# A change to a kernel

A Trainium2 kernel in raw Bass. Each change is traced through the code before it is run; then its result is given, and at the end why.

## The inputs

The reference program's inputs, by name, type and shape:

~~~text
x: float32 [128, 128, 2048]
itok_B_0_15: int32 [128]
itok_B_8_3872: int32 [128]
L0_cond_weights: float32 [16, 128, 128]
L1_cond_log_dt: float32 [128]
L1_cond_C: float32 [128, 64, 2]
L1_cond_log_A_real: float32 [128, 64]
L1_cond_A_imag: float32 [128, 64]
L1_cond_D: float32 [128]
~~~

## The kernel

This version passes the check below. Parts that the changes do not touch are left out, as marked.

~~~python
import concourse.bass as bass
from concourse import mybir
from contextlib import ExitStack
B, H, T = 128, 128, 2048
P = 128
N = 64
NCOND = 16
CHUNK = 256
NSEG = 2
SEG = T // NSEG
NCH = SEG // CHUNK
NBLK = SEG // P
BANK = 512
NQ = SEG // BANK
SLOTS = 4
GROUPS = H // SLOTS
AHEAD = 4
ROWS_FIRST = B + AHEAD
SETUP = 2, 4, 19, 20, 28, 29
ROW_GROUPS = (B - AHEAD) // SLOTS
PAD = 1024
PIECE = 256
COPIES = 16
KROW = P + CHUNK
ROUND = 12582912.0
LOG2E = 1.4426950408889634
LN2 = (0.693359375, -2.12194440e-4)
TWO_PI = (6.28125, 1.9350051879882812e-3, 3.019915981956752e-7)
INV_2PI = 0.15915494309189535
SIN_SCALE = 6.283185
EXP_POLY = [1 / 5040, 1 / 720, 1 / 120, 1 / 24, 1 / 6, 0.5, 1.0, 1.0]
HIGH, LOW = 17, 16
NEXP = HIGH + LOW
NTRIG = 2 * NEXP
COL_P1, COL_P2, COL_Q1, COL_Q2 = 0, HIGH, 2 * HIGH, 2 * HIGH + LOW
COL_M, COL_R, COL_DP = NTRIG, NTRIG + 2, NTRIG + 4
NCOL = NTRIG + 5
HS = 16
C_EYE, C_SWAP, C_ONES, C_TAU, C_OFF, C_EXP, C_DELTA = 0, 128, 256, 384, 384 + NTRIG, 384 + 2 * NTRIG, 384 + 2 * NTRIG + NEXP
NCONST = C_DELTA + CHUNK
def s4d_program(nc, x, cond, length, weights, log_dt, c_in, log_a_real, a_imag, d_in, const_in, out):
    fp32, fp32r, int32, uint8 = mybir.dt.float32, mybir.dt.float32r, mybir.dt.int32, mybir.dt.uint8
    ALU = mybir.AluOpType
    ACT = mybir.ActivationFunctionType
    x1_dram = [nc.dram_tensor(f"x1_scratch{i}", (B, H * SEG + PAD), fp32, kind="Internal").ap() for i in range(NSEG)]
    k_dram = nc.dram_tensor("k_scratch", (H, COPIES, 3 * KROW), fp32, kind="Internal").ap()
    b_dram = nc.dram_tensor("b_scratch", (H, P, 4 * P), fp32, kind="Internal").ap()
    edge_dram = nc.dram_tensor("edge_scratch", (H, P, B), fp32, kind="Internal").ap()
    ctx = ExitStack()
    with ctx:
        def sb(name, shape, dt=fp32):
            return ctx.enter_context(nc.sbuf_tensor(name, shape, dt))
        def sem(name):
            return ctx.enter_context(nc.semaphore(name))
        views = ExitStack()
        tile_r = [views.enter_context(nc.sbuf_tensor(f"tile_r{i}", [P, SEG], fp32r)) for i in range(SLOTS)]
# ... lines 57 to 60 left out
        row_x = [sb(f"row_x{i}", [P, SEG]) for i in range(SLOTS)]
# ... lines 62 to 99 left out
        def early(name, shape):
            return set_up.enter_context(nc.sbuf_tensor(name, shape, fp32))
# ... lines 102 to 116 left out
        x_hi = [sb(f"x_hi{i}", [P, SEG], fp32r) for i in range(2)]
        x_lo = [sb(f"x_lo{i}", [P, SEG], fp32r) for i in range(2)]
        w_hi = [sb(f"w_hi{i}", [P, P], fp32r) for i in range(2)]
        w_lo = [sb(f"w_lo{i}", [P, P], fp32r) for i in range(2)]
        bank = [ctx.enter_context(nc.psum_tensor(f"bank{i}", [P, BANK], fp32)) for i in range(8)]
# ... lines 122 to 132 left out
        row_halved = sem("row_halved")
        row_split = sem("row_split")
        row_made = sem("row_made")
# ... lines 136 to 170 left out
        u_ready = sem("u_ready")
        s_made = sem("s_made")
        s_ready = sem("s_ready")
        s_half = sem("s_half")
        s_split = sem("s_split")
        y_made = sem("y_made")
        y_seen = sem("y_seen")
        y_taken = sem("y_taken")
# ... lines 179 to 193 left out
        def row_groups(eng, group, *setup):
            group(0)
            for first, last, share in zip((1,) + SETUP, SETUP + (GROUPS,), setup + (None,)):
                with eng.Fori(first, last) as g:
                    group(g)
                if share:
                    share()
            for g in range(GROUPS, ROWS_FIRST // SLOTS):
                group(g)
        def channel_groups(eng, group):
            group(0, 0, True)
            with eng.Fori(1, ROW_GROUPS - 1) as g:
                group(g, 0, True)
            group(ROW_GROUPS - 1, 0, True)
            for g in range(ROW_GROUPS, GROUPS):
                group(g, 0, False)
            with eng.Fori(GROUPS, NSEG * GROUPS - 1) as g:
                group(g, 1, False)
            group(NSEG * GROUPS - 1, 1, False)
        def later(g, j, seg, d):
            k, gd = g * SLOTS + (j + d), g + (j + d) // SLOTS
            if isinstance(g, int):
                if k >= NSEG * H:
                    return None
                seg = k // H
            return seg, k, gd
        def states_before(seg, k):
            return k * NCH if seg == 0 else k * (NCH - 1) + H
        def splits_before(seg, k):
            return k * (NCH - 1) if seg == 0 else k * NCH - H
        def mats_before(seg, k):
            return k * 2 if seg == 0 else k + H
        def e_before(seg, k):
            return k * 3
        block = ctx.enter_context(nc.Block())
        NSETUP = 7
        @block.sync
        def _(sp):
# ... lines 232 to 239 left out
            sp.dma_start(d_bc[:, :], d_in.rearrange("(a h) -> a h", a=1).to_broadcast([P, H])).then_inc(consts_in, 16)
            def load_row(n, j, seg, b):
                if not (isinstance(n, int) and n < SLOTS):
                    sp.wait_ge(row_made, n * NQ - (SLOTS - 1) * NQ)
                sp.dma_start(row_x[j][:, :], x[bass.ds(b, 1), :, seg * SEG:(seg + 1) * SEG].rearrange("a c t -> (a c) t")).then_inc(x_loaded[j], 16)
            def rows(g, seg):
                for j in range(SLOTS):
                    n = g * SLOTS + j
                    load_row(n, j, seg, n if seg == 0 else n - B)
            def load_x1(seg, k, j, gd):
                if isinstance(k, int) and k % H == 0:
                    for i in range(SLOTS):
                        sp.wait_ge(x1_stored[i], 16 * (B // SLOTS) * (seg + 1))
                if not (isinstance(k, int) and k < SLOTS):
                    sp.wait_ge(x2_stored[j], gd * 16)
                sp.dma_start(tile[j], x1_dram[seg][:, bass.ds(k * SEG - seg * H * SEG, SEG)]).then_inc(x1_loaded[j], 16)
            def store_kernel(k, j):
                i = j % 2
                sp.wait_ge(k_ready, k + 1)
                sp.dma_start(k_dram[bass.ds(k, 1), :, :].rearrange("a s w -> (a s) w"), k_rows[i][:, :, :].rearrange("s n w -> s (n w)")).then_inc(k_stored[i], 16)
            def load_toeplitz(seg, k, j, gd):
                if seg == 0:
                    sp.wait_ge(k_stored[j % 2], gd * 32 + (j // 2 + 1) * 16)
                else:
                    sp.wait_ge(y_made, k * NQ - 3 * NQ)
                row = k_dram[bass.ds(k - seg * H, 1), 0:1, 0:1]
                for n, dst, first in ((1, t_hi[j][:, :].bitcast(fp32), 0), (2, t_lo[j][:, :].bitcast(fp32), 0), (0, toep[j][:, :], P)):
                    skewed = bass.AP(row.tensor, row.offset + (n * KROW + first), [[3 * KROW + P // COPIES, COPIES], [1, P // COPIES], [1, CHUNK - first]])
                    sp.dma_start(dst, skewed).then_inc(toep_loaded[j], 16)
            def store_x2(seg, k, j):
                sp.wait_ge(y_taken, k * NQ + NQ)
                sp.dma_start(out[:, bass.ds(k - seg * H, 1), seg * SEG:(seg + 1) * SEG].rearrange("b a t -> b (a t)"), tile[j]).then_inc(x2_stored[j], 16)
            def load_edge(k, j):
                i = j % 2
                if isinstance(k, int) and k < H + 2:
                    sp.wait_ge(edge_saved[i], 16 * (H // 2))
                else:
                    sp.wait_ge(y_made, k * NQ - NQ)
                sp.dma_start(edge[i][:, :], edge_dram[bass.ds(k - H, 1), :, :].rearrange("a n b -> (a n) b")).then_inc(edge_loaded[i], 16)
            def store_b(k, j):
                sp.wait_ge(b_ready, k + 1)
                sp.dma_start(b_dram[bass.ds(k, 1), :, :].rearrange("a s n -> (a s) n"), b_mat[j][:, :, :, :].bitcast(fp32).rearrange("s h a n -> s (h a n)")).then_inc(b_stored[j], 16)
            def load_b(k, j):
                if isinstance(k, int) and k < H + SLOTS:
                    sp.wait_ge(b_stored[j], 16 * GROUPS)
                sp.wait_ge(y_made, k * NQ - 3 * NQ)
                sp.dma_start(b_mat[j][:, :, :, :].bitcast(fp32).rearrange("s h a n -> s (h a n)"), b_dram[bass.ds(k - H, 1), :, :].rearrange("a s n -> (a s) n")).then_inc(b_loaded[j], 16)
            rows(0, 0)
            with sp.Fori(1, SETUP[-1] + 1) as g:
                rows(g, 0)
            sp.wait_ge(pads_zeroed, 2)
            for k in range(2):
                store_kernel(k, k)
                store_b(k, k)
            with sp.Fori(SETUP[-1] + 1, GROUPS) as g:
                rows(g, 0)
            for g in range(GROUPS, ROWS_FIRST // SLOTS):
                rows(g, 1)
            load_toeplitz(0, 0, 0, 0)
            sp.wait_ge(par_ready, 1)
            for k in range(3):
                load_x1(0, k, k, 0)
            for n in range(ROWS_FIRST, ROWS_FIRST + 3):
                load_row(n, n % SLOTS, 1, n - B)
            def channels(g, seg, with_rows):
                for j in range(SLOTS):
                    k = g * SLOTS + j
                    after, then, third = (later(g, j, seg, d) for d in (1, 2, 3))
                    j1, j2, j3 = ((j + d) % SLOTS for d in (1, 2, 3))
                    if after and after[0] == 0:
                        load_toeplitz(0, k + 1, j1, after[2])
                    if then and then[0] == 1:
                        load_toeplitz(1, k + 2, j2, then[2])
                    if third and third[0] == 1:
                        load_b(k + 3, j3)
                    if with_rows and not (isinstance(g, int) and k + 3 >= B - AHEAD):
                        load_row(k + ROWS_FIRST + 3, j3, 1, k + AHEAD + 3)
                    if after and after[0] == 0 and not (isinstance(k, int) and k == 0):
                        store_b(k + 1, j1)
                    if then and then[0] == 0:
                        store_kernel(k + 2, j2)
                    if third:
                        load_x1(third[0], third[1], j3, third[2])
                    if seg == 0:
                        sp.wait_ge(s_ready, states_before(0, k) + NCH)
                        sp.dma_start(edge_dram[bass.ds(k, 1), :, :].rearrange("a n b -> (a n) b"), edge[j % 2][:, :]).then_inc(edge_saved[j % 2], 16)
                    if then and then[0] == 1:
                        load_edge(k + 2, j2)
                    store_x2(seg, k, j)
            channel_groups(sp, channels)
            for j in range(SLOTS):
                sp.wait_ge(x2_stored[j], 16 * NSEG * GROUPS)
        @block.gpsimd
        def _(pool):
            done = [0]
            def link(ins):
                done[0] += 1
                ins.then_inc(pool_step, 1)
                pool.wait_ge(pool_step, done[0])
            for i in range(2):
                pool.memset(k_rows[i][:, :, CHUNK:KROW], 0.0).then_inc(pads_zeroed, 1)
# ... lines 341 to 344 left out
            def bc(ap, k):
                return ap.unsqueeze(2).to_broadcast([P, HS, k])
# ... lines 347 to 368 left out
            def make_e(seg, k, j):
                if not (isinstance(k, int) and k < SLOTS):
                    pool.wait_ge(y_made, k * NQ - 3 * NQ)
                    pool.wait_ge(e_ready, e_before(seg, k))
                if seg == 0:
# ... lines 374 to 391 left out
            def split_row(m, j):
                i = j % 2
                pool.wait_ge(row_halved, m + 1)
                pool.tensor_tensor(w_lo[i][:, :], w_sel[j][:, :], w_hi[i][:, :].bitcast(fp32), ALU.subtract)
                for at in range(0, SEG, PIECE):
                    cols = slice(at, at + PIECE)
                    last = pool.tensor_tensor(x_lo[i][:, cols], row_x[j][:, cols], x_hi[i][:, cols].bitcast(fp32), ALU.subtract)
                last.then_inc(row_split, 1)
            for m in range(2):
                split_row(m, m)
            def channels(g, with_rows):
                for j in range(SLOTS):
                    make_e(0, g * SLOTS + j, j)
                    if with_rows or j < 2:
                        split_row(g * SLOTS + (j - 2), (j + 2) % SLOTS)
            with pool.Fori(1, ROW_GROUPS) as g:
# ... lines 408 to 414 left out
        def _(act):
            def base_sines():
                act.wait_ge(base_arg, 1)
                nc.scalar.activation(trig_out[:, :, :], trig_arg[:, :, :], ACT.Sin, scale=SIN_SCALE).then_inc(base_trig, 1)
            def pick_w(n, j):
                if isinstance(n, int) and n == 0:
                    act.wait_ge(w_ready, 1)
                if not (isinstance(n, int) and n < SLOTS):
                    act.wait_ge(row_made, n * NQ - (SLOTS - 1) * NQ)
                which = act.value_load(cond_sb[0:1, bass.ds(n, 1)], min_val=0, max_val=NCOND - 1)
                nc.scalar.activation(w_sel[j][:, :], w_all[:, bass.ds(which, 1), :].rearrange("c k d -> c (k d)"), ACT.Copy).then_inc(w_picked, 1)
            def halve_x(m, j, q):
                i, n, cols = j % 2, m + ROWS_FIRST, slice(q * BANK, (q + 1) * BANK)
                if q == 0:
                    act.wait_ge(x_loaded[j], n * 4 + (16 - j * 4))
                ins = nc.scalar.activation(x_hi[i][:, cols], row_x[j][:, cols], ACT.Copy)
                if q == NQ - 1:
                    ins.then_inc(row_halved, 1)
            def condition_of(m):
                return act.value_load(cond_sb[0:1, bass.ds(m + ROWS_FIRST, 1)], min_val=0, max_val=NCOND - 1)
            def halve_w(m, j, which):
                n = m + ROWS_FIRST
                act.wait_ge(row_made, n * NQ - NQ)
                w = w_all[:, bass.ds(which, 1), :].rearrange("c k d -> c (k d)")
                nc.scalar.activation(w_sel[j][:, :], w, ACT.Copy)
                nc.scalar.activation(w_hi[j % 2][:, :], w, ACT.Copy)
            def take_row(n, j, q, from_bank):
                if q == 0 and not (isinstance(n, int) and n < SLOTS):
                    act.wait_ge(x1_stored[j], n * 4 - j * 4)
                act.wait_ge(row_made, n * NQ + (q + 1))
                nc.scalar.activation(row_y[j][:, q * BANK:(q + 1) * BANK], from_bank[:, :], ACT.Copy).then_inc(row_taken, 1)
            def store_row(n, j, seg, b):
                act.wait_ge(row_taken, n * NQ + NQ)
                act.dma_start(x1_dram[seg][bass.ds(b, 1), 0:H * SEG].rearrange("a (h t) -> (a h) t", t=SEG), row_y[j][:, :]).then_inc(x1_stored[j], 16)
            def rows(g):
                for j in range(SLOTS):
                    n = g * SLOTS + j
                    for q in range(NQ):
                        take_row(n, j, q, bank[(j % 2) * NQ + q])
                        if q == 0:
                            pick_w(n + 2, (j + 2) % SLOTS)
                    if isinstance(g, int) and g >= GROUPS:
                        store_row(n, j, 1, n - B)
                    else:
                        store_row(n, j, 0, n)
            def keep_parameters():
                act.wait_ge(turned_done, 5)
                for n, dst in enumerate((ar_t[:, :], f_t[:, :], table[:, :, COL_M], table[:, :, COL_M + 1])):
                    last = nc.scalar.activation(dst, bank[4][:, n * P:(n + 1) * P], ACT.Copy)
                last.then_inc(turned_kept, 1)
                nc.scalar.activation(ck_all[:, :, 0], bank[5][:, 0:P], ACT.Copy).then_inc(turned_kept, 1)
            def make_sines(half):
                act.wait_ge(sin_arg, H // HS)
                part = table[:, half * (H // 2):(half + 1) * (H // 2), 0:NTRIG]
                nc.scalar.activation(part, part, ACT.Sin, scale=SIN_SCALE).then_inc(sin_done, 1)
            def keep_b(k, j):
                act.wait_ge(gen_made, k + 1)
                act.wait_ge(k_made, k + 1)
                if not (isinstance(k, int) and k < SLOTS):
                    act.wait_ge(b_stored[j], k * 4 - j * 4)
                nc.scalar.activation(b_hi[j], b_part, ACT.Copy).then_inc(b_half, 1)
            def halve_e(seg, k, j):
                act.wait_ge(e_ready, e_before(seg, k) + 3)
                nc.scalar.activation(e_hi[j][:, :], e_mat[j][:, :], ACT.Copy).then_inc(e_half, 1)
            def first_matrices(k):
                for e in ((0, 1), (2,))[k]:
                    halve_e(0, e, e)
                keep_b(k, k)
            act.wait_ge(consts_in, 16 * (NSETUP + 1))
            act.wait_ge(w_in, 32)
            nc.scalar.activation(eye_r[:, :], eye, ACT.Copy).then_inc(eye_made, 1)
            pick_w(0, 0)
            pick_w(1, 1)
            row_groups(act, rows, base_sines, keep_parameters, lambda: make_sines(0), lambda: make_sines(1), lambda: first_matrices(0), lambda: first_matrices(1))
            def keep_u(k, j, q):
                act.wait_ge(u_made, k * NQ + (q + 1))
                blocks = t_bank[q][:, :].rearrange("s (k b) -> s k b", b=B)
                nc.scalar.activation(u_odd[j % 2][:, 2 * q:2 * q + 2, :], blocks[:, 1::2, :], ACT.Copy)
                nc.scalar.activation(u_hi[j % 2][:, 4 * q:4 * q + 4, :], blocks, ACT.Copy).then_inc(u_half, 1)
            def keep_s(seg, k, j, c):
                made = states_before(seg, k) + c
                act.wait_ge(s_made, made)
                if c == NCH and not (isinstance(k, int) and k < 2):
                    act.wait_ge(edge_saved[j % 2], k * 8 - j % 2 * 8)
                dst = edge[j % 2] if c == NCH else state[c]
                nc.scalar.activation(dst[:, :], s_bank[j % 2][:, (c - 1) * P:c * P], ACT.Copy).then_inc(s_ready, 1)
                if c < NCH:
                    act.wait_ge(s_ready, made)
                    nc.scalar.activation(s_hi[c][:, :], state[c][:, :], ACT.Copy).then_inc(s_half, 1)
            def halve_edge(k, j, gd):
                act.wait_ge(edge_loaded[j % 2], gd * 32 + (j // 2 + 1) * 16 - 16 * H // 2)
                act.wait_ge(y_made, k * NQ)
                nc.scalar.activation(s_hi[0][:, :], edge[j % 2][:, :], ACT.Copy).then_inc(s_half, 1)
            for q in range(NQ):
                keep_u(0, 0, q)
            halve_w(0, 0, condition_of(0))
            for q in range(NQ):
                halve_x(0, 0, q)
            def channels(g, seg, with_rows):
                for j in range(SLOTS):
                    k = g * SLOTS + j
                    j1, j2 = (j + 1) % SLOTS, (j + 2) % SLOTS
                    after, then, third = (later(g, j, seg, d) for d in (1, 2, 3))
                    if seg == 1:
                        halve_edge(k, j, g)
                    next_row = with_rows and not (isinstance(g, int) and k + 1 >= B - AHEAD)
                    if next_row:
                        which = condition_of(k + 1)
                    keep_s(seg, k, j, 1)
                    if next_row:
                        halve_w(k + 1, j1, which)
                        halve_x(k + 1, j1, 0)
                    if after:
                        keep_u(k + 1, j1, 0)
                    keep_s(seg, k, j, 2)
                    if after:
                        keep_u(k + 1, j1, 1)
                    keep_s(seg, k, j, 3)
                    if with_rows:
                        take_row(k + ROWS_FIRST, j, 0, row_bank)
                    if next_row:
                        halve_x(k + 1, j1, 1)
                    if then and then[0] == 0:
                        keep_b(k + 2, j2)
                    if third:
                        halve_e(third[0], k + 3, (j + 3) % SLOTS)
                    if seg == 0:
                        keep_s(seg, k, j, NCH)
                    if with_rows:
                        take_row(k + ROWS_FIRST, j, 1, row_bank)
                        store_row(k + ROWS_FIRST, j, 1, k + AHEAD)
            channel_groups(act, channels)
        @block.vector
        def _(dve):
            done = [0]
            def link(ins):
                done[0] += 1
                ins.then_inc(dve_step, 1)
                dve.wait_ge(dve_step, done[0])
            v = nc.vector
# ... lines 555 to 586 left out
            def complex_mult(o_re, o_im, a_re, a_im, b_re, b_im, conj=False):
                link(v.tensor_tensor(w0, a_re, b_re, ALU.mult))
                link(v.tensor_tensor(w1, a_im, b_im, ALU.mult))
                link(v.tensor_tensor(o_re, w0, w1, ALU.add if conj else ALU.subtract))
                link(v.tensor_tensor(w0, a_im, b_re, ALU.mult))
                link(v.tensor_tensor(w1, a_re, b_im, ALU.mult))
                link(v.tensor_tensor(o_im, w0, w1, ALU.subtract if conj else ALU.add))
# ... lines 594 to 618 left out
            dve.sem_inc(decay_done, 1)
            def mats(seg, k, j):
                i, p = j % 2, par[j]
                dve.wait_ge(par_ready, k + 1)
                if seg == 0 and not (isinstance(k, int) and k < 2):
                    dve.wait_ge(gen_made, k - 1)
                if not (isinstance(k, int) and k < 4):
                    dve.wait_ge(y_made, k * NQ - 3 * NQ)
                def pairs(dst, col):
                    return v.tensor_tensor(dst[:, :].rearrange("p (a n) -> p a n", a=2), halves[:, :].unsqueeze(1).to_broadcast([P, 2, N]),
                                           p[:, col:col + 2].unsqueeze(2).to_broadcast([P, 2, N]), ALU.mult)
                pairs(r_mat[j], COL_R).then_inc(mats_ready, 1)
                if seg == 0:
                    pairs(m_mat[i], COL_M).then_inc(mats_ready, 1)
            def keep_k(k, j):
                i = j % 2
                dve.wait_ge(gen_made, k + 1)
                if not (isinstance(k, int) and k < 2):
                    dve.wait_ge(k_stored[i], k * 8 - i * 8)
                v.scalar_tensor_tensor(k_rows[i][:, 0, 0:CHUNK], delta[0:COPIES, CHUNK - 1::-1], par[j][0:COPIES, COL_DP:COL_DP + 1],
                                       k_part[0:COPIES, :], ALU.mult, ALU.add).then_inc(k_made, 1)
            def halve_k(k, j):
                row = k_rows[j % 2]
                dve.wait_ge(k_made, k + 1)
                v.tensor_copy(row[:, 1, 0:CHUNK].bitcast(fp32r), row[:, 0, 0:CHUNK]).then_inc(k_half, 1)
            def split_k(k, j):
                row = k_rows[j % 2]
                dve.wait_ge(k_half, k + 1)
                v.tensor_tensor(row[:, 2, 0:CHUNK].bitcast(fp32r), row[:, 0, 0:CHUNK], row[:, 1, 0:CHUNK], ALU.subtract).then_inc(k_ready, 1)
            def split_b(k, j):
                dve.wait_ge(b_half, k + 1)
                v.tensor_tensor(b_lo[j], b_part, b_hi[j].bitcast(fp32), ALU.subtract).then_inc(b_ready, 1)
            def split_e(k, j):
                dve.wait_ge(e_half, k + 1)
                v.tensor_tensor(e_lo[j][:, :], e_mat[j][:, :], e_hi[j][:, :].bitcast(fp32), ALU.subtract).then_inc(e_split, 1)
            def split_u(k, j, q):
                dve.wait_ge(u_half, k * NQ + (q + 1))
                blocks = slice(4 * q, 4 * q + 4)
                v.tensor_tensor(u_lo[j % 2][:, blocks, :], t_bank[q][:, :].rearrange("s (k b) -> s k b", b=B),
                                u_hi[j % 2][:, blocks, :].bitcast(fp32), ALU.subtract).then_inc(u_ready, 1)
            def split_s(seg, k, j, c):
                dve.wait_ge(s_half, splits_before(seg, k) + (c + seg))
                whole = edge[j % 2] if c == 0 else state[c]
                v.tensor_tensor(s_lo[c][:, :], whole[:, :], s_hi[c][:, :].bitcast(fp32), ALU.subtract).then_inc(s_split, 1)
            def take_y(seg, k, j, q):
                dve.wait_ge(y_made, k * NQ + (q + 1))
                dve.sem_inc(y_seen, 1)
                cols = slice(q * BANK, (q + 1) * BANK)
                v.copy_predicated(tile[j][:, cols], mask[:, seg * SEG + q * BANK:seg * SEG + (q + 1) * BANK], y_bank[q][:, :]).then_inc(y_taken, 1)
            dve.wait_ge(pads_zeroed, 2)
            for k in range(2):
                mats(0, k, k)
                split_e(k, k)
            for k in range(2):
                keep_k(k, k)
                halve_k(k, k)
                split_k(k, k)
                split_b(k, k)
                if k == 0:
                    mats(0, 2, 2)
                    split_e(2, 2)
            for q in range(NQ):
                split_u(0, 0, q)
            def channels(g, seg, with_rows):
                for j in range(SLOTS):
                    k = g * SLOTS + j
                    j1, j2 = (j + 1) % SLOTS, (j + 2) % SLOTS
                    after, then = later(g, j, seg, 1), later(g, j, seg, 2)
                    if seg == 1:
                        split_s(seg, k, j, 0)
                    split_s(seg, k, j, 1)
                    third = later(g, j, seg, 3)
                    if third:
                        mats(third[0], k + 3, (j + 3) % SLOTS)
                    if then and then[0] == 0:
                        keep_k(k + 2, j2)
                    if after:
                        split_u(k + 1, j1, 0)
                    split_s(seg, k, j, 2)
                    if then and then[0] == 0:
                        halve_k(k + 2, j2)
                    if after:
                        split_u(k + 1, j1, 1)
                    if then and then[0] == 0:
                        split_k(k + 2, j2)
                    split_s(seg, k, j, 3)
                    take_y(seg, k, j, 0)
                    if then and then[0] == 0:
                        split_b(k + 2, j2)
                    if third:
                        split_e(k + 3, (j + 3) % SLOTS)
                    take_y(seg, k, j, 1)
            channel_groups(dve, channels)
        @block.tensor
        def _(pe):
            mm = nc.tensor.matmul
            pe.wait_ge(w_in, 32)
            def turn_parameters():
                pe.wait_ge(base_done, 1)
                for n in range(5):
                    nc.tensor.transpose(bank[4 + n // 4][:, (n % 4) * P:(n % 4 + 1) * P], turned[:, n, :], eye).then_inc(turned_done, 1)
            def row_product(n, j, q, to_bank):
                if q == 0:
                    pe.wait_ge(x_loaded[j], n * 4 + (16 - j * 4))
                    pe.wait_ge(w_picked, n + 1)
                if not (isinstance(n, int) and n < 2):
                    pe.wait_ge(row_taken, n * NQ + (q + 1 - 2 * NQ))
                mm(to_bank[:, :], w_sel[j][:, :], row_x[j][:, q * BANK:(q + 1) * BANK], start=True, stop=True).then_inc(row_made, 1)
            def rows(g):
                for j in range(SLOTS):
                    for q in range(NQ):
                        row_product(g * SLOTS + j, j, q, bank[(j % 2) * NQ + q])
            def turn(k, j, q):
                if not (isinstance(k, int) and k == 0):
                    pe.wait_ge(u_ready, k * NQ + (q - 1))
                for n in range(4):
                    at = (4 * q + n) * P
                    ins = nc.tensor.transpose(t_bank[q][:, n * P:(n + 1) * P].bitcast(fp32r), tile_r[j][:, at:at + P], eye_r[:, :])
                ins.then_inc(u_made, 1)
            def make_mats(k, j):
                i = j % 2
                pe.wait_ge(e_ready, e_before(0, k) + 3)
                pe.wait_ge(mats_ready, mats_before(0, k) + 2)
                pe.wait_ge(e_split, k + 1)
                if not (isinstance(k, int) and k == 0):
                    pe.wait_ge(b_ready, k)
                split_mm(k_part, ck[i][:, 0:1].to_broadcast([P, P]), ck[i][:, 1:2].to_broadcast([P, P]), e_hi[j][:, :], e_lo[j][:, :], start=True, stop=True)
                for p in range(2):
                    ins = mm(b_part[:, p, :], e_mat[j][:, p * P:(p + 1) * P], m_mat[i][:, :], start=True, stop=True)
                ins.then_inc(gen_made, 1)
            def split_mm(to, w_hi, w_lo, m_hi, m_lo, start, stop):
                mm(to, w_hi, m_hi, start=start, stop=False, skip_group_check=True)
                mm(to, w_hi, m_lo, start=False, stop=False, skip_group_check=True)
                return mm(to, w_lo, m_hi, start=False, stop=stop, skip_group_check=True)
            def row_in_parts(m, j, q):
                i, cols = j % 2, slice(q * BANK, (q + 1) * BANK)
                if q == 0:
                    pe.wait_ge(row_split, m + 1)
                pe.wait_ge(row_taken, m * NQ + (ROWS_FIRST * NQ + q))
                split_mm(row_bank[:, :], w_hi[i][:, :], w_lo[i][:, :], x_hi[i][:, cols], x_lo[i][:, cols], start=True, stop=True).then_inc(row_made, 1)
            def drive(seg, k, j):
                i, n = j % 2, NCH - seg
                if seg == 0:
                    pe.wait_ge(b_ready, k + 1)
                else:
                    pe.wait_ge(b_loaded[j], k * 4 + (16 - j * 4 - 4 * H))
                pe.wait_ge(u_ready, k * NQ + NQ)
                if not (isinstance(k, int) and k < 2):
                    pe.wait_ge(s_ready, states_before(seg, k - 1))
                u = [a[i][:, :, :].rearrange("s (c p) b -> s c p b", p=2)[:, 0:n, :, :] for a in (u_hi, u_lo)]
                for p in range(2):
                    ins = split_mm(s_bank[i][:, 0:n * P], b_hi[j][:, p, :], b_lo[j][:, p, :], u[0][:, :, p, :], u[1][:, :, p, :],
                                   start=(p == 0), stop=(p == 1))
                if seg == 0:
                    ins.then_inc(s_made, 1)
            def advance(seg, k, j, c):
                if c == 0:
                    pe.wait_ge(edge_loaded[j % 2], k * 8 + (16 - j % 2 * 8 - 8 * H))
                    whole = edge[j % 2]
                else:
                    pe.wait_ge(s_ready, states_before(seg, k) + c)
                    whole = state[c]
                mm(s_bank[j % 2][:, c * P:(c + 1) * P], r_mat[j][:, :], whole[:, :], start=False, stop=True, skip_group_check=True).then_inc(s_made, 1)
            def chunk_columns(c):
                return y_bank[c // 2][:, (c % 2) * CHUNK:(c % 2 + 1) * CHUNK]
            def from_chunk(k, j, c):
                i, y = j % 2, chunk_columns(c)
                split_mm(y, u_hi[i][:, 2 * c, :], u_lo[i][:, 2 * c, :], t_hi[j][:, CHUNK - 1::-1], t_lo[j][:, CHUNK - 1::-1], start=(c % 2 == 0), stop=False)
                mm(y[:, P:CHUNK], u_odd[i][:, c, :], toep[j][:, P - 1::-1], start=False, stop=True, skip_group_check=True)
            def from_state(seg, k, j, c):
                pe.wait_ge(s_split, splits_before(seg, k) + (c + seg))
                ins = split_mm(chunk_columns(c), s_hi[c][:, :], s_lo[c][:, :], e_hi[j][:, CHUNK - 1::-1], e_lo[j][:, CHUNK - 1::-1], start=False, stop=True)
                if c % 2:
                    ins.then_inc(y_made, 1)
            def channels(g, seg, with_rows):
                for j in range(SLOTS):
                    k = g * SLOTS + j
                    j1, j2 = (j + 1) % SLOTS, (j + 2) % SLOTS
                    after, then = later(g, j, seg, 1), later(g, j, seg, 2)
                    drive(seg, k, j)
                    if seg == 1:
                        pe.wait_ge(mats_ready, mats_before(1, k) + 1)
                    pe.wait_ge(toep_loaded[j], k * 12 + (48 - j * 12))
                    pe.wait_ge(e_split, k + 1)
                    for c in range(NCH):
                        if c >= 1 - seg and c < NCH - seg:
                            advance(seg, k, j, c)
                        if c % 2 == 0 and not (isinstance(k, int) and k == 0):
                            pe.wait_ge(y_taken, k * NQ + (c // 2 - 1))
                        from_chunk(k, j, c)
                        if c - 1 >= 1 - seg:
                            from_state(seg, k, j, c - 1)
                        if c == 0 and then and then[0] == 0:
                            make_mats(k + 2, j2)
                        if c == 0 and after:
                            pe.wait_ge(x1_loaded[j1], after[2] * 16 + 16)
                            for q in range(NQ):
                                turn(k + 1, j1, q)
                        if with_rows and c % 2:
                            row_in_parts(k, j, c // 2)
                    from_state(seg, k, j, NCH - 1)
            row_groups(pe, rows, None, turn_parameters, None, None, lambda: make_mats(0, 0), lambda: make_mats(1, 1))
            pe.wait_ge(turned_kept, 2)
            pe.wait_ge(row_taken, ROWS_FIRST * NQ)
            pe.wait_ge(x1_loaded[0], 16)
            pe.wait_ge(eye_made, 1)
            for q in range(NQ):
                turn(0, 0, q)
            channel_groups(pe, channels)
_INS = ["x", "itok_B_0_15", "itok_B_8_3872", "L0_cond_weights", "L1_cond_log_dt", "L1_cond_C",
        "L1_cond_log_A_real", "L1_cond_A_imag", "L1_cond_D"]
def _constants(np):
    c = np.zeros((P, NCONST), np.float32)
    rows = np.arange(P)
    c[rows, C_EYE + rows] = 1.0
# ... lines 834 to 843 left out
def kernel(**inputs):
# ... lines 845 to 849 left out
    for name, a in [(n, np.ascontiguousarray(inputs[n])) for n in _INS] + [("constants", _constants(np))]:
        arrays[f"in_{name}"] = a
        args.append(nc.dram_tensor(f"in_{name}", a.shape, mybir.dt.from_np(a.dtype), kind="ExternalInput").ap())
    out = nc.dram_tensor("out_0", (B, H, T), mybir.dt.float32, kind="ExternalOutput").ap()
# ... lines 854 to 857 left out
~~~

## The check

Each version is built for the chip and then run in the instruction-level simulator with its race detector on. The run must end, and the outputs must be finite and agree with the reference within bounds. A version can fail by a data race, a semaphore race, a deadlock, NaN or inf, wrong values, a read of memory that it has not written, or a refusal by the build. The simulator fills memory that was never written with NaN and refuses most reads of bytes that still belong to an earlier tile. The race detector takes semaphore waits and drains, with what follows from them, as order. Queue order serves between TensorE's matmuls and transposes, except in the row-tile case below; on another engine it does not order a compute instruction's write after an earlier compute instruction's read, whatever the distance. It also counts as data races, when nothing orders them, two engines on one PSUM bank and 32-partition quadrant, reads included; two matmuls from different row tiles of one tiling mode into one bank and quadrant; and two Pool instructions in which different Q7 cores both read or both write the same 16 partitions, the cores being counted from each operand's start partition. A wait on an engine's compute instruction covers its earlier compute instructions. Most reads of SBUF or PSUM bytes last written under another tensor's name are refused, padding included.

## Change 1, to the kernel above

~~~diff
--- before.py
+++ after.py
@@ -274,7 +274,8 @@
                 if isinstance(k, int) and k < H + 2:
                     sp.wait_ge(edge_saved[i], 16 * (H // 2))
                 else:
-                    sp.wait_ge(y_made, k * NQ - NQ)
+                    sp.wait_ge(s_split, k * NCH - (2 * NCH + H - 1))
+                    sp.wait_ge(s_made, k * (NCH - 1) + (H + 1 - 2 * (NCH - 1)))
                 sp.dma_start(edge[i][:, :], edge_dram[bass.ds(k - H, 1), :, :].rearrange("a n b -> (a n) b")).then_inc(edge_loaded[i], 16)
             def store_b(k, j):
                 sp.wait_ge(b_ready, k + 1)
@@ -295,9 +296,13 @@
                 rows(g, 0)
             for g in range(GROUPS, ROWS_FIRST // SLOTS):
                 rows(g, 1)
-            load_toeplitz(0, 0, 0, 0)
+            for k in range(2):
+                load_toeplitz(0, k, k, 0)
             sp.wait_ge(par_ready, 1)
-            for k in range(3):
+            load_x1(0, 0, 0, 0)
+            store_kernel(2, 2)
+            store_b(2, 2)
+            for k in range(1, 3):
                 load_x1(0, k, k, 0)
             for n in range(ROWS_FIRST, ROWS_FIRST + 3):
                 load_row(n, n % SLOTS, 1, n - B)
@@ -306,25 +311,25 @@
                     k = g * SLOTS + j
                     after, then, third = (later(g, j, seg, d) for d in (1, 2, 3))
                     j1, j2, j3 = ((j + d) % SLOTS for d in (1, 2, 3))
-                    if after and after[0] == 0:
-                        load_toeplitz(0, k + 1, j1, after[2])
-                    if then and then[0] == 1:
-                        load_toeplitz(1, k + 2, j2, then[2])
+                    if with_rows and not (isinstance(g, int) and k + 3 >= B - AHEAD):
+                        load_row(k + ROWS_FIRST + 3, j3, 1, k + AHEAD + 3)
+                    if then and then[0] == 0 and not (isinstance(k, int) and k == 0):
+                        store_b(k + 2, j2)
+                    if then:
+                        load_toeplitz(then[0], k + 2, j2, then[2])
+                    if then and then[0] == 1 and not (isinstance(k, int) and k < H):
+                        load_edge(k + 2, j2)
                     if third and third[0] == 1:
                         load_b(k + 3, j3)
-                    if with_rows and not (isinstance(g, int) and k + 3 >= B - AHEAD):
-                        load_row(k + ROWS_FIRST + 3, j3, 1, k + AHEAD + 3)
-                    if after and after[0] == 0 and not (isinstance(k, int) and k == 0):
-                        store_b(k + 1, j1)
-                    if then and then[0] == 0:
-                        store_kernel(k + 2, j2)
                     if third:
-                        load_x1(third[0], third[1], j3, third[2])
+                        load_x1(third[0], k + 3, j3, third[2])
                     if seg == 0:
                         sp.wait_ge(s_ready, states_before(0, k) + NCH)
                         sp.dma_start(edge_dram[bass.ds(k, 1), :, :].rearrange("a n b -> (a n) b"), edge[j % 2][:, :]).then_inc(edge_saved[j % 2], 16)
-                    if then and then[0] == 1:
+                    if then and then[0] == 1 and isinstance(k, int) and k < H:
                         load_edge(k + 2, j2)
+                    if third and third[0] == 0:
+                        store_kernel(k + 3, j3)
                     store_x2(seg, k, j)
             channel_groups(sp, channels)
             for j in range(SLOTS):
@@ -426,6 +431,7 @@
             def halve_x(m, j, q):
                 i, n, cols = j % 2, m + ROWS_FIRST, slice(q * BANK, (q + 1) * BANK)
                 if q == 0:
+                    act.wait_ge(row_made, n * NQ - NQ)
                     act.wait_ge(x_loaded[j], n * 4 + (16 - j * 4))
                 ins = nc.scalar.activation(x_hi[i][:, cols], row_x[j][:, cols], ACT.Copy)
                 if q == NQ - 1:
@@ -433,8 +439,6 @@
             def condition_of(m):
                 return act.value_load(cond_sb[0:1, bass.ds(m + ROWS_FIRST, 1)], min_val=0, max_val=NCOND - 1)
             def halve_w(m, j, which):
-                n = m + ROWS_FIRST
-                act.wait_ge(row_made, n * NQ - NQ)
                 w = w_all[:, bass.ds(which, 1), :].rearrange("c k d -> c (k d)")
                 nc.scalar.activation(w_sel[j][:, :], w, ACT.Copy)
                 nc.scalar.activation(w_hi[j % 2][:, :], w, ACT.Copy)
@@ -505,39 +509,38 @@
                 act.wait_ge(edge_loaded[j % 2], gd * 32 + (j // 2 + 1) * 16 - 16 * H // 2)
                 act.wait_ge(y_made, k * NQ)
                 nc.scalar.activation(s_hi[0][:, :], edge[j % 2][:, :], ACT.Copy).then_inc(s_half, 1)
+            keep_b(2, 2)
             for q in range(NQ):
                 keep_u(0, 0, q)
-            halve_w(0, 0, condition_of(0))
             for q in range(NQ):
                 halve_x(0, 0, q)
+            halve_w(0, 0, condition_of(0))
             def channels(g, seg, with_rows):
                 for j in range(SLOTS):
                     k = g * SLOTS + j
-                    j1, j2 = (j + 1) % SLOTS, (j + 2) % SLOTS
-                    after, then, third = (later(g, j, seg, d) for d in (1, 2, 3))
+                    j1, j3 = (j + 1) % SLOTS, (j + 3) % SLOTS
+                    after, third = later(g, j, seg, 1), later(g, j, seg, 3)
+                    next_row = with_rows and not (isinstance(g, int) and k + 1 >= B - AHEAD)
+                    if next_row:
+                        for q in range(NQ):
+                            halve_x(k + 1, j1, q)
+                        which = condition_of(k + 1)
                     if seg == 1:
                         halve_edge(k, j, g)
-                    next_row = with_rows and not (isinstance(g, int) and k + 1 >= B - AHEAD)
-                    if next_row:
-                        which = condition_of(k + 1)
                     keep_s(seg, k, j, 1)
                     if next_row:
                         halve_w(k + 1, j1, which)
-                        halve_x(k + 1, j1, 0)
-                    if after:
-                        keep_u(k + 1, j1, 0)
                     keep_s(seg, k, j, 2)
-                    if after:
-                        keep_u(k + 1, j1, 1)
+                    if third:
+                        halve_e(third[0], k + 3, j3)
+                    for q in range(NQ):
+                        if after:
+                            keep_u(k + 1, j1, q)
                     keep_s(seg, k, j, 3)
                     if with_rows:
                         take_row(k + ROWS_FIRST, j, 0, row_bank)
-                    if next_row:
-                        halve_x(k + 1, j1, 1)
-                    if then and then[0] == 0:
-                        keep_b(k + 2, j2)
-                    if third:
-                        halve_e(third[0], k + 3, (j + 3) % SLOTS)
+                    if third and third[0] == 0:
+                        keep_b(k + 3, j3)
                     if seg == 0:
                         keep_s(seg, k, j, NCH)
                     if with_rows:
@@ -669,7 +672,7 @@
             for k in range(2):
                 mats(0, k, k)
                 split_e(k, k)
-            for k in range(2):
+            for k in range(3):
                 keep_k(k, k)
                 halve_k(k, k)
                 split_k(k, k)
@@ -682,31 +685,28 @@
             def channels(g, seg, with_rows):
                 for j in range(SLOTS):
                     k = g * SLOTS + j
-                    j1, j2 = (j + 1) % SLOTS, (j + 2) % SLOTS
-                    after, then = later(g, j, seg, 1), later(g, j, seg, 2)
+                    j1, j3 = (j + 1) % SLOTS, (j + 3) % SLOTS
+                    after, third = later(g, j, seg, 1), later(g, j, seg, 3)
+                    makes = third and third[0] == 0
                     if seg == 1:
                         split_s(seg, k, j, 0)
                     split_s(seg, k, j, 1)
-                    third = later(g, j, seg, 3)
                     if third:
-                        mats(third[0], k + 3, (j + 3) % SLOTS)
-                    if then and then[0] == 0:
-                        keep_k(k + 2, j2)
-                    if after:
-                        split_u(k + 1, j1, 0)
+                        mats(third[0], k + 3, j3)
                     split_s(seg, k, j, 2)
-                    if then and then[0] == 0:
-                        halve_k(k + 2, j2)
-                    if after:
-                        split_u(k + 1, j1, 1)
-                    if then and then[0] == 0:
-                        split_k(k + 2, j2)
+                    if third:
+                        split_e(k + 3, j3)
+                    for q in range(NQ):
+                        if after:
+                            split_u(k + 1, j1, q)
                     split_s(seg, k, j, 3)
+                    if makes:
+                        keep_k(k + 3, j3)
                     take_y(seg, k, j, 0)
-                    if then and then[0] == 0:
-                        split_b(k + 2, j2)
-                    if third:
-                        split_e(k + 3, (j + 3) % SLOTS)
+                    if makes:
+                        halve_k(k + 3, j3)
+                        split_b(k + 3, j3)
+                        split_k(k + 3, j3)
                     take_y(seg, k, j, 1)
             channel_groups(dve, channels)
         @block.tensor
@@ -793,8 +793,8 @@
             def channels(g, seg, with_rows):
                 for j in range(SLOTS):
                     k = g * SLOTS + j
-                    j1, j2 = (j + 1) % SLOTS, (j + 2) % SLOTS
-                    after, then = later(g, j, seg, 1), later(g, j, seg, 2)
+                    j1, j3 = (j + 1) % SLOTS, (j + 3) % SLOTS
+                    after, third = later(g, j, seg, 1), later(g, j, seg, 3)
                     drive(seg, k, j)
                     if seg == 1:
                         pe.wait_ge(mats_ready, mats_before(1, k) + 1)
@@ -806,10 +806,10 @@
                         if c % 2 == 0 and not (isinstance(k, int) and k == 0):
                             pe.wait_ge(y_taken, k * NQ + (c // 2 - 1))
                         from_chunk(k, j, c)
+                        if c == 2 and third and third[0] == 0:
+                            make_mats(k + 3, j3)
                         if c - 1 >= 1 - seg:
                             from_state(seg, k, j, c - 1)
-                        if c == 0 and then and then[0] == 0:
-                            make_mats(k + 2, j2)
                         if c == 0 and after:
                             pe.wait_ge(x1_loaded[j1], after[2] * 16 + 16)
                             for q in range(NQ):
@@ -818,6 +818,7 @@
                             row_in_parts(k, j, c // 2)
                     from_state(seg, k, j, NCH - 1)
             row_groups(pe, rows, None, turn_parameters, None, None, lambda: make_mats(0, 0), lambda: make_mats(1, 1))
+            make_mats(2, 2)
             pe.wait_ge(turned_kept, 2)
             pe.wait_ge(row_taken, ROWS_FIRST * NQ)
             pe.wait_ge(x1_loaded[0], 16)
~~~

### Trace

1. The hunks, in order.
 - Sync `load_edge`: `y_made >= 2k-2` becomes waits on `s_split` and `s_made`; buffer `edge[i]`.
 - Sync prologue: `load_toeplitz` for k=0,1, then `store_kernel(2)` and `store_b(2)` between the `load_x1` calls.
 - Sync `channels`: new order; Toeplitz two ahead, `store_b` k+2, `store_kernel` k+3, `load_edge` early for k >= H.
 - Activation: the `row_made` wait moves from `halve_w` to `halve_x`; `keep_b(2,2)` is added; `keep_b` runs at k+3; orders change.
 - Vector: `keep_k`, `halve_k`, `split_k`, `split_b` run three ahead, with three in the prologue.
 - Tensor: `make_mats(2,2)` is added to the prologue; in the loop `make_mats(k+3)` sits at c==2 before `from_state(1)`.

2. Constants: NCH=4, NQ=2, H=128, SLOTS=4. `s_split` receives 3 per channel in segment 0 and 4 in segment 1, so before k (segment 1) it is 4k-128. `s_made` receives 4 per channel in segment 0 (drive plus c=1..3) and 3 from `advance` in segment 1 for c=0..2; before k it is 3k+128. Both agree with `splits_before` and `states_before`.

3. `load_edge(K)` for K >= 130 waits `s_split >= 4K-135`. For K=130 that is 385, and before k=128 the count is 384, so 385 is `split_s(1,128,0)`, the Vector read of `edge[0]`. The `s_made` wait is 3K+125 = 515; before 128 it is 512. `advance(1,128,0)` gives 513 and c=1, c=2 give 514 and 515, so all three are covered. The Activation read `halve_edge` precedes the `split_s` that waits on `s_half`. All three readers of `edge[0]` close. K=129 takes the first branch, as k < H+2; its `edge_saved` wait is in place.

4. Where is it issued? For integer k < H `load_edge(k+2)` occurs late for k=126,127, giving K=128,129. For k=128 in segment 1 the group is a Fori register, since the loop starts at g=32, so `isinstance(k, int)` is false and the early form runs with K=130. The last integer group has k=252..255 and then=254,255, where early also runs. Each K is loaded once. Can Sync at k=128 block early on `s_made` 515 while `advance` needs something Sync issues later? `advance(1,128,2)` needs x1 128 (issued at 125), Toeplitz 128 (at 126), `load_b` 128 (at 125), edge 128 (at 126). No cycle there.

5. Toeplitz order. In channel k, `load_toeplitz(0,k+2)` waits `k_stored[j2%2]` for K=k+2. `gd*32+(j//2+1)*16` with K=2, j=2: 32, meaning stores of 0 and 2. The prologue's `store_kernel(2,2)` precedes it. For K=3 at k=1, `store_kernel(3)` is issued at k=0's end. The Toeplitz wait covers the reload of k's DRAM row. What protects overwriting `t_hi[j2]`, last read for channel K-4 = k-2? In segment 0 the old form loaded K=k+1 with old reader k-3. The new one overwrites channel k-2's operand, so Tensor reads of k-2 must be ordered by `k_stored` of K, hence `store_kernel(K)` ← `k_ready` ← Vector `split_k(K)`, which is in Vector channel K-3 = k-1 after `take_y(k-1,0)`, which waits `y_made >= 2(k-1)+1`. That covers all matmuls of channel k-2, since `y_made` 2(k-1) ends it. The order closes transitively. In addition Sync's own `store_x2(k-1)` waited `y_taken`.

6. `store_b(k+2)` waits `b_ready >= k+3`, produced by Vector `split_b(k+2)` in channel k-1 after `make_mats(k+2)`. It precedes Sync `store_x2(k)`. `store_b` for 0,1 and 2 is in the prologue; k=0 is skipped in the loop, then k=1 stores 3. Count per `b_stored[j]`: no gap. `keep_b(K)` overwrites `b_hi[j]` after `b_stored[j] >= 4K-4j`, i.e. 16*gd, the store of K-4 being issued in Sync channel K-6. The Tensor reader of `b_hi[K-4]` is `drive(K-4)`; `keep_b(K)` waits `gen_made >= K+1`, and `make_mats(K)` is in channel K-3, after `drive(K-4)`. Order closes. For `b_lo`, `split_b` waits `b_half`, fine.

7. `b_part` and `k_part` in PSUM: `make_mats(K)` waits `b_ready >= K`. Vector's `split_b(K-1)` follows `keep_k(K-1)`, and Activation's `keep_b(K-1)` comes before it through `b_half`. So all readers are done. `keep_b` also waits `k_made`, which keeps Activation off while Vector's `keep_k` reads. Could Vector then collide with Activation? After `keep_k(K)`, Vector runs `halve_k` and `split_k` on SBUF, and `split_b` waits for `b_half`. Separate, provided they touch only that bank.

8. Is that bank shared with the row banks in the prologue? The bank assignments are in omitted lines. `make_mats(0)` and `make_mats(1)` ran during the row groups while `bank[0..3]` were in use, and `make_mats(2)` adds nothing on a new bank. `make_mats(2)` needs `e_ready` 9, `mats_ready` 6, `e_split` 3 and `b_ready` 2. Vector order is mats 0, `split_e` 0, mats 1, `split_e` 1, then keep_k(0)...split_b(0), `mats(2)`, `split_e(2)`, then k=1, then k=2. `mats(0,2)` waits `gen_made >= 1`; satisfied by `make_mats(0)`. `split_e(2)` needs `halve_e(0,2)` on Activation, in `first_matrices(1)`, which issues it before `keep_b(1)`. Good.

9. `keep_k(2)` waits `k_stored[0] >= 2*8 = 16`: `store_kernel(0)` comes from the earlier Sync loop. `split_k(2)` gives `k_ready` 3, and Sync's `store_kernel(2)` waits that. `keep_b(2)` on Activation needs `gen_made` 3 and `k_made` 3, before `keep_u(0)`. Tensor runs `make_mats(2)` before `turn(0)`. Does any of this need Activation's later work? It does not. Sync sits in `load_toeplitz(1)` on `k_stored[1]`, already issued. `ck` for k=2: `ck[i]`/`par` are produced from `make_e` on Pool for 2; `make_e(seg,k,j)` is partly omitted. Pool's prologue must reach `make_e(0,2,2)`; `e_ready` 9 was already required by `first_matrices(1)`'s `halve_e(0,2,2)`.

10. What does the omitted `make_e` use to guard `ck[i]`, a two-slot buffer? Its writer waits on `y_made >= 2k-6` at k, i.e. through channel k-4. `make_mats(k-2)` read `ck[i]` in old channel k-4 and now in channel k-5, earlier, so any adequate guard stays adequate. If it waits `gen_made >= k-1`, it is met sooner. `m_mat[i]` is guarded by `gen_made >= k-1`; `mats(K)` in Vector channel K-3 needs `make_mats(K-2)` in Tensor channel K-5: met.

11. Does `make_mats(k+3)` in Tensor channel k meet its needs? It needs `mats_ready` for k+3 (Vector channel k after `split_s(1)`), `e_split` k+4 (Vector after `split_s(2)`), `b_ready` k+3 (`split_b(k+2)` in Vector channel k-1). The call is at c==2 after `advance(2)` and `from_chunk(2)`, but before `from_state(1)`. Vector `split_s(2)` needs `s_half` for state 2, from `keep_s(2)`, whose `s_made` is `advance(c=1)`: done. Activation then runs `halve_e(k+3)` right after `keep_s(2)`, needing Pool's `e_ready`. `from_chunk(2)` waits `y_taken >= 2k`. Nothing waits on `from_state(1)`'s `y_made` first? Vector's `take_y(0)` comes later than `split_e`. Pool's `make_e(k+3)` waits `y_made >= 2(k+3)-6 = 2k`: channel k-1 complete, met.

12. Pool interleaving: `make_e(k+3)` follows `split_row(k)` (at k+2 `make_e`, then `split_row(k)`). `split_row(k)` waits `row_halved >= k+1`, from Activation `halve_x(k)`, now in Activation channel k-1 at the start. But `w_sel` and `w_hi` come from `halve_w(k)`, which in the new order runs after `halve_x(k)` and carries no semaphore of its own.

13. Does `row_halved` still cover `halve_w`? `split_row` reads `w_sel[j]` and `w_hi[i]` after only `row_halved >= m+1`. The increment is on the last `halve_x`. Previously `halve_w(m)` was issued before it: channel order `halve_w(k+1)`, `halve_x(0)`, ..., `halve_x(1)`. The new prologue is `halve_x(0,0,q)` for q=0,1, then `halve_w(0,0,...)`. So the increment of `row_halved` to 1 sits on an instruction issued before the two `nc.scalar.activation` writes of `w_sel[0]` and `w_hi[0]`. Pool's first `tensor_tensor(w_lo[0], w_sel[0], w_hi[0], subtract)` then has no wait on those writes.

14. Does another increment order them? `split_row(0)` on Pool has only `row_halved`. In the loop, `split_row(k+1)` follows `make_e(0,k+3)`, which waits `y_made >= 2k`; that is the end of Tensor channel k-1, while `halve_w(k+1)` runs in Activation channel k after `keep_s(k,1)`. Nothing there is later than `halve_w`. For m=0, `split_row(0)` runs after the setup Pool work, with no dependence on Activation's later `s_ready`. The diff touches neither `split_row` nor `w_hi`'s semaphores, and the printed `halve_w` has no `then_inc`.

15. `row_in_parts` on Tensor reads `w_hi[i]` after `row_split >= m+1` only, so it inherits the gap. The first data: `w_hi[0]` has no printed earlier writer, so Pool could also read unwritten bytes if it were early; `w_sel[0]` would hold an earlier row's weight. On the simulated schedule Pool waits until `row_halved`=1, then starts while Activation is executing `condition_of(0)`, a value load, and then two copies. Thus the unordered read is also likely to be early in fact.

16. The moved wait itself: `halve_x` waits `row_made >= 2n-2`, covering Tensor's row n-1; `x_hi[i]` reuse against m-2 closes, and `halve_w` after it on the same queue is covered too. Thus write-after-read is sound; only the read-after-write fails.

17. Ranking. The `w_sel`/`w_hi` pair between Activation writes and Pool reads is unordered at m=0 and every later row, on any schedule. Its readings could be a race (B), never-written `w_hi[0]` read (G or E), or wrong values. `_constants` and parts of `make_e` are left out but do not bear on this. The detector reports the unordered pair; a refused read of `w_hi[0]` is the rival if the simulator meets the unwritten bytes first. The forecast is a failure, most probably as a data race.

Verdict before the run: it fails with a data race (chance of passing: 4 in 100).

### Result

The version failed with a data race.

~~~text
RaceCondition: Single-core race (core 0)
READ(w_sel0) without proper synchronization with prior op WRITE(w_sel0) which is Activation instruction #552, but this READ is only synchronized with Activation instructions through #551.
Prior Instruction I-2940 : ACT Activation out=[dt.float32@w_sel0_set:[[128, 128], [1, 128]]] in=[dt.float32@w_all_set:R[Activation_tmp_2938][[2048, 128], [1, 128]], 0, 1, 0] func=ActivationFunctionType.Copy 
Current Instruction I-1260 :  PL TensorTensor wait:S[row_halved]>=1 out=[dt.float32r@w_lo0_set:[[128, 128], [1, 128]]] in=[dt.float32@w_sel0_set:[[128, 128], [1, 128]], dt.float32@w_hi0_set:[[128, 128], [1, 128]]] op=AluOpType.subtract 
~~~

## Trying a fix

Step 13 of the trace found this. Pool instruction I-1260 reads `w_sel0` after `row_halved>=1`, which reaches Activation #551, the last `halve_x` copy; `halve_w` writes it in #552, I-2940. The signal must follow the `w_hi` copy, which also covers `x_hi` while keeping the new order.

~~~diff
--- before.py
+++ after.py
@@ -434,7 +434,5 @@
                     act.wait_ge(row_made, n * NQ - NQ)
                     act.wait_ge(x_loaded[j], n * 4 + (16 - j * 4))
-                ins = nc.scalar.activation(x_hi[i][:, cols], row_x[j][:, cols], ACT.Copy)
-                if q == NQ - 1:
-                    ins.then_inc(row_halved, 1)
+                nc.scalar.activation(x_hi[i][:, cols], row_x[j][:, cols], ACT.Copy)
             def condition_of(m):
                 return act.value_load(cond_sb[0:1, bass.ds(m + ROWS_FIRST, 1)], min_val=0, max_val=NCOND - 1)
@@ -442,5 +440,5 @@
                 w = w_all[:, bass.ds(which, 1), :].rearrange("c k d -> c (k d)")
                 nc.scalar.activation(w_sel[j][:, :], w, ACT.Copy)
-                nc.scalar.activation(w_hi[j % 2][:, :], w, ACT.Copy)
+                nc.scalar.activation(w_hi[j % 2][:, :], w, ACT.Copy).then_inc(row_halved, 1)
             def take_row(n, j, q, from_bank):
                 if q == 0 and not (isinstance(n, int) and n < SLOTS):
~~~

`row_halved` still rises once per row, now after both `x_hi` copies, `w_sel` and `w_hi`, so `split_row` is ordered behind all of them. Row k+1 is signalled after `keep_s(seg, k, j, 1)`, before `halve_e(k+3)`; Pool makes e k+3 before it splits row k+1, so no cycle appears. The `row_made` wait in `halve_x` also covers the later weight copies. What remains is a hidden fault in the other moved lines or a left-out guard. Chance of passing: 88 in 100.

The patched version passed the check.

The run confirms that an increment on the `w_hi` copy orders Pool's reads, and that the moved lines hide no second fault that the check sees; it was not run on a chip. This is a cure that keeps the new order and adds no wait. It gives up one overlap: Pool's `x_lo` subtraction of row k+1 can no longer start before `keep_s(seg, k, j, 1)`.

## Why change 1 failed

The deciding rule is from the check's text: a wait on an engine's compute instruction covers its earlier compute instructions, not later ones. Before the change `halve_w` came before the last `halve_x`, so that increment covered the weight copies as well.

A chip could be harmed too: the Trainium skill's architecture page says that engines run in parallel and that unsynced access to the same memory is a real hazard.

The trace in hindsight. The forecast before the first run was right. Step 13 decided it, with step 14 excluding another order.

- Step 3, "3K+125 = 515", is false: `H + 1 - 2 * (NCH - 1)` is 123, so K=130 waits for 513. Its "so all three are covered" is false too: 513 covers just the advance at c == 0, which is the only one that reads `edge`, so the three readers of `edge[0]` do close. Step 4 repeats 515.
- Step 7's order after `keep_k` is the prologue's. In the loop `take_y(seg, k, j, 0)` comes next and reads `y_bank[0]`, and `split_b` precedes `split_k`.
- Step 15, "an earlier row's weight", is false: `pick_w(n + 2, ...)` at n=130 already put row 132's weight in `w_sel[0]`.
- Step 15, "after `row_split >= m+1` only", omits the `row_taken` wait, which covers `halve_w(m)` for m >= 1, and the `s_ready` wait of `advance` at c == 1, which comes first and covers m = 0 too. So Tensor's own read of `w_hi` is ordered; what it inherits is a bad `w_lo`.
- Step 16, "covers Tensor's row n-1", is false: 2n-2 covers rows through n-2.

Steps 8, 9 and 10 rest in part on left-out lines, as does step 17's "every later row". The failing run settles m=0, and the patched version orders every row.

To carry over. When a change reorders producers on one engine's queue, check that the instruction carrying the semaphore increment still comes after every write that the waiting engine reads on the strength of that wait alone.
